# A change to a kernel

A Trainium2 kernel in raw Bass. Each change is traced through the code before it is run; then its result is given, and at the end why.

## The inputs

From the reference program:

~~~python
kernel_name = 'mk_decoder_postln_d1_seqx_r8_ee6d6b'
~~~

The reference program's inputs, by name, type and shape:

~~~text
x: float32 [2, 512, 128]
ctx_1024: float32 [2, 154, 128]
L0_attn_Wq: float32 [128, 128]
L0_attn_Wk: float32 [128, 128]
L0_attn_Wv: float32 [128, 128]
L0_attn_Wf: float32 [128, 16]
L0_attn_Wbet: float32 [128, 16]
L0_attn_Wo: float32 [128, 128]
L0_attn_delta: float32 [16]
L0_attn_lamb_params: float32 [128]
L0_attn_norm_weight: float32 [128]
L0_attn_gate_w1: float32 [128, 8]
L0_attn_gate_w2: float32 [8, 128]
L0_xattn_Wq: float32 [128, 128]
L0_xattn_bq: float32 [128]
L0_xattn_Wk: float32 [128, 128]
L0_xattn_bk: float32 [128]
L0_xattn_Wv: float32 [128, 128]
L0_xattn_bv: float32 [128]
L0_xattn_Wo: float32 [128, 128]
L0_xattn_bo: float32 [128]
L0_ffn_keys: float32 [16, 128]
L0_ffn_w1: float32 [16, 512, 128]
L0_ffn_b1: float32 [16, 512]
L0_ffn_w2: float32 [16, 128, 512]
L0_ffn_b2: float32 [16, 128]
L0_ffn_rw: float32 [16, 128]
L0_ffn_rb: float32 [16]
~~~

## The kernel

This version passes the check below. Parts that the changes do not touch are left out, as marked.

~~~python
from contextlib import ExitStack
import concourse.bass as bass
from concourse import mybir
F32 = mybir.dt.float32
F32R = mybir.dt.float32r
U32 = mybir.dt.uint32
ALU = mybir.AluOpType
ACT = mybir.ActivationFunctionType
AX = mybir.AxisListType
P = 128
B, S, D = 2, 512, 128
H, DH = 16, 8
TB = S // P
G = TB * H
C = 154
CR = C - P
NQ = H // 4
E, F = 16, 512
FC = F // P
TOPK = 4
LAMBDA_LOWER = 0.25
L2_EPS = 1e-6
NORM_EPS = 1e-5
SM_SCALE = DH ** -0.5
LNEXP = "natural_log_exp_and_others"
GELU_SET = "gelu_and_others"
def bc(ap, axis, n):
    v = ap.unsqueeze(axis)
    shape = list(v.shape)
    shape[axis] = n
    return v.broadcast_to(tuple(shape))
def decoder_layer(nc, xTok, xT, ctxT, wqkv, wsmall, gw2, wo, cols, rowsb, xw, keysrw, b2, w1T, w2T, b1T, consts, out):
    ctx = ExitStack()
    with ctx:
        def sb(name, shape, dt=F32):
            return ctx.enter_context(nc.sbuf_tensor(name, shape, dt))
        def sem(name):
            return ctx.enter_context(nc.semaphore(name))
        def f(ap):
            return ap.bitcast(F32)
        PS = ctx.enter_context(nc.psum_tensor("PS", [P, 8, 512], F32))
        epst = sb("epst", [P, 2])
        x_sb = sb("x_sb", [P, B, TB, D])
        xT_sb = sb("xT_sb", [P, B, S])
        ctxT_sb = sb("ctxT_sb", [P, B, C])
        wqkv_sb = sb("wqkv_sb", [P, 3, D])
# ... lines 47 to 57 left out
        rb_row = rows_sb[:, 3 * D:3 * D + E]
        ident = const_sb[:, 0:P]
        headones = const_sb[:, P:2 * P]
        sel = const_sb[:, 2 * P:2 * P + DH * P].rearrange("p (j n) -> p j n", j=DH)
# ... lines 62 to 76 left out
        KS = sb("KS", [P, B, NQ, 4, C], F32R)
# ... lines 78 to 91 left out
        M = sb("M", [P, DH, DH + 1, G])
        U = Akk[:].rearrange("p k (j g) -> p k j g", g=G)
# ... lines 94 to 108 left out
        QS = sb("QS", [P, NQ, S], F32R)
# ... lines 110 to 130 left out
        w1H = sb("w1H", [P, 2, F], F32R)
        w1L = sb("w1L", [P, 2, F], F32R)
        w1_sb = wrep[:, 0, :, :].rearrange("p j n -> p (j n)").rearrange("p (k n) -> p k n", k=2)
        w2_sb = wrep[:, 1, :, :].rearrange("p j n -> p (j n)").rearrange("p (k c n) -> p k c n", k=2, c=FC)
        b1_sb = sb("b1_sb", [P, 2, FC])
        fin = x_sb
        scratch = Pt[:].rearrange("p r s -> p (r s)")
        kx = scratch[:, 0:NQ * B * C].rearrange("p (q n) -> p q n", q=NQ)
        vx = scratch[:, NQ * B * C:NQ * B * C + 2 * B * D].rearrange("p (k b n) -> p k b n", k=2, b=B)
        kE = scratch[:, 4 * S - E:]
        scratch = Osb[:].rearrange("p q s -> p (q s)")
        kxS = scratch[:, 0:NQ * B * C].bitcast(F32R).rearrange("p (q n) -> p q n", q=NQ)
        ctxR = scratch[:, NQ * B * C:NQ * B * C + B * 4 * 32].rearrange("p (b a n) -> p b a n", b=B, a=4)
        softtmp = scratch[:, 4 * S - D:]
        names = """ld_first ld_attn ld_late kk_free pool_set wrepv_ready w3_ready ctxR_ready lamb_abs lamb_ln lamb_ready wrep_ready
        k_ready q_ready zb_ready zf_ready gh_ready g2_ready ksum_ready ksq_ready kcp_ready ghc_ready beta_ready
        f_ready gate_ready qsq_ready qcp_ready kinv_ready qinv_ready kvec_ready qss_ready qn_ready
        rep_ready rep_used eliminated zeros_ready kk_ready tr_ready m_ready solved qsT_ready okv_ready oT_ready og_ready
        ogsq_ready ogms_ready ogr_ready attn_ready attny_ready stats_ready rstd_ready x1_ready x1T_ready x1T_sb
        xq_ready qh_ready ql_ready ms_ready mx_ready nmx_ready nm_ready mh_ready qm_ready sc_ready p_ready pv_done
        ox_sb xt_ready on_ready onT_ready onT_sb xy_ready x2_ready x2T_ready x2H_ready x2L_ready lg_ready xsq_ready
        w4_diff w4_ready g_ready gT_ready gT_sb acc_in_ready acc_init keysq_ready key_ready kE_sb kx_ready kx_sb
        vx_ready vx_sb rc_ready ks_ready v_ready cE_ready kxS_ready pool_rows factor_row ws_ready gslot_ready
        dve_chain act_chain pool_chain h_ready gelu_ready y_ready acc_done out_done fin_ready"""
        s = {n: sem(n) for n in names.split()}
        ld_w1 = [sem(f"ld_w1_{i}") for i in range(2)]
        ld_w2 = [sem(f"ld_w2_{i}") for i in range(2)]
        ld_b1 = [sem(f"ld_b1_{i}") for i in range(2)]
        wh_ready = [sem(f"wh_ready_{i}") for i in range(2)]
        block = ctx.enter_context(nc.Block())
        N_FIRST, N_ATTN, N_LATE = 5, 12, 6
        FIRST = ["k", "q", "ksum", "zb", "zf", ("rep", 0), ("rep", 1), "gh", ("rep", 2), ("rep", 3), ("rep", 4), "g2",
                 ("rep", 5), ("rep", 6), ("rep", 7), ("rep", 8), ("rep", 9)]
        FRONT = (FIRST + [("tr", 0), ("tr", 1)]
                 + [item for m in range(2, 8) for item in (("rep", m + 8), ("tr", m))],
                 FIRST + [("tr", m) for m in range(4)] + [("rep", DH + 2), ("rep", DH + 3)]
                 + [("tr", m) for m in range(4, 8)] + [("rep", n) for n in range(DH + 4, 2 * DH)])
        def front_bank(b, item):
            return FRONT[b].index(item) % 4
        def front_read(item, b):
            if isinstance(item, tuple):
                kind, n = item
                return ("rep_used", 16 * b + n + 1) if kind == "rep" else ("m_ready", 8 * b + n + 1)
            return {"q": "qcp_ready", "k": "kcp_ready", "zb": "beta_ready", "zf": "f_ready", "ksum": "kinv_ready",
                    "gh": "ghc_ready", "g2": "gate_ready"}[item], b + 1
        def h_bank(b, n):
            return n % 2 if b == 0 else (0, 1, 6, 7)[n % 4]
        def y_bank(u):
            return 2 + u % 2
        TAIL = dict(solutions=21, head_outputs=22, head_squares=25, attn_projection=27, x1_rows=29,
                    x1_transposes=31, cross_queries=32, score_maxima=34, maxima=42, scores=44, head_rows=47,
                    norm_transposes=48, cross_projection=49, x2_rows=51, x2_transposes=53, logits=54,
                    weigh=55, gate_transposes=58, bias_rows=59)
        GATES_0 = 3
        POOL_ROW, POOL_COLUMNS = 5, 4
        def update_rows(engine, scratch, k, i0, i1, step, halves=(0, 1), signal="pool_rows"):
            ni, nj = i1 - i0, DH + 1 - i0
            upd = scratch[:, 0:ni * nj * G].rearrange("p (i j g) -> p i j g", i=ni, j=nj)
            if 0 in halves:
                step(engine.tensor_tensor(upd, bc(M[:, k, i0:i1, :], 2, nj), bc(U[:, k, i0 - 1:, :], 1, ni), ALU.mult))
            if 1 in halves:
                step(engine.tensor_tensor(M[:, i0:i1, i0:, :], M[:, i0:i1, i0:, :], upd, ALU.subtract), signal)
        @block.sync
        def _(sp):
            for n, (dst, src) in enumerate((
                    (wqkv_sb[:], wqkv), (xT_sb[:, 0], xT[:, 0]), (wsmall_sb[:], wsmall), (cols_sb[:], cols),
                    (const_sb[:, 0:2 * P], consts[:, 0:2 * P]), (gw2_sb[:], gw2), (rows_sb[:, 0:D], rowsb[0]),
                    (ctxT_sb[:], ctxT), (xT_sb[:, 1], xT[:, 1]), (const_sb[:, 2 * P:], consts[:, 2 * P:]),
                    (x_sb[:], xTok), (wo_sb[:], wo))):
                sp.dma_start(dst, src).then_inc(s["ld_first" if n < N_FIRST else "ld_attn"], 16)
            for dst, src in ((rows_sb[:, D:2 * D], rowsb[1]), (rows_sb[:, 2 * D:3 * D], rowsb[2]),
                             (rows_sb[:, 3 * D:], rowsb[3]), (xw_sb, xw), (keysrw_sb, keysrw), (b2_sb, b2)):
                sp.dma_start(dst[:], src).then_inc(s["ld_late"], 16)
            def of(t, e, names):
                return t[e] if isinstance(e, int) else t[bass.ds(e, 1)].rearrange(f"o p {names} -> (o p) {names}")
            def first_weights(k, e, done):
                sp.wait_ge(s["ws_ready"], done)
                sp.dma_start(w1_sb[:, k, :], of(w1T, e, "n")).then_inc(ld_w1[k], 16)
            def second_weights(k, e, done, gelus):
                sp.wait_ge(s["gelu_ready"], gelus)
                sp.dma_start(b1_sb[:, k, :], of(b1T, e, "n")).then_inc(ld_b1[k], 16)
                sp.wait_ge(s["y_ready"], done)
                sp.dma_start(w2_sb[:, k, :, :], of(w2T, e, "c n")).then_inc(ld_w2[k], 16)
            def loop_weights(b, i, k):
                second_weights(k, sp.snap(i * 2 + k), sp.snap(i * 2 + (E * b + k - 1)),
                               sp.snap(i * (2 * FC) + FC * (E * b + k - 1)))
                first_weights(k, sp.snap(i * 2 + (k + 2)), sp.snap(i * 2 + (E * b + k + 1)))
            sp.wait_ge(s["rep_used"], 24)
            for k in range(2):
                sp.dma_start(w1_sb[:, k, :], w1T[k]).then_inc(ld_w1[k], 16)
                sp.dma_start(b1_sb[:, k, :], b1T[k]).then_inc(ld_b1[k], 16)
            for k in range(2):
                first_weights(k, 2 + k, 1 + k)
            sp.wait_ge(s["rep_used"], 32)
            for k in range(2):
                sp.dma_start(w2_sb[:, k, :, :], w2T[k]).then_inc(ld_w2[k], 16)
            with sp.Fori(1, E // 2 - 1) as i:
                for k in range(2):
                    loop_weights(0, i, k)
            for k in range(2):
                second_weights(k, E - 2 + k, E - 3 + k, FC * (E - 3 + k))
                first_weights(k, k, E - 1 + k)
            with sp.Fori(0, E // 2 - 1) as i:
                for k in range(2):
                    loop_weights(1, i, k)
            for k in range(2):
                second_weights(k, E - 2 + k, 2 * E - 3 + k, FC * (2 * E - 3 + k))
            for b in range(B):
                sp.wait_ge(s["fin_ready"], TB * (b + 1))
                sp.dma_start(out[:, b], fin[:, b]).then_inc(s["out_done"], 16)
            sp.wait_ge(s["out_done"], 16 * B)
        @block.tensor
        def _(pe):
            mm = nc.tensor.matmul
            def inc(ins, name):
                ins.then_inc(s[name], 1)
            def front(b, item):
                n = FRONT[b].index(item)
                bank = n % 4
                before = FRONT[b][bank:n:4]
                if before:
                    name, value = front_read(before[-1], b)
                    pe.wait_ge(s[name], value)
                elif b:
                    name, value = front_read(FRONT[b - 1][bank::4][-1], b - 1)
                    pe.wait_ge(s[name], value)
                xt = xT_sb[:, b, :]
                o = PS[:, bank, :]
                if item == "q":
                    for t in range(TB):
                        last = mm(o[:, t * P:(t + 1) * P], xt[:, t * P:(t + 1) * P], wq, start=True, stop=True)
                    inc(last, "q_ready")
                elif item == "k":
                    inc(mm(o, wqkv_sb[:, 1, :], xt, start=True, stop=True), "k_ready")
                elif item == "zb":
                    inc(mm(o, wfb[:, 1, :], xt, start=True, stop=True), "zb_ready")
                elif item == "zf":
                    inc(mm(o, wfb[:, 0, :], xt, start=True, stop=True), "zf_ready")
                elif item == "ksum":
                    pe.wait_ge(s["ksq_ready"], b + 1)
                    inc(mm(o, headones, sq, start=True, stop=True), "ksum_ready")
                elif item == "gh":
                    inc(mm(o[0:DH, :], gw1, xt, start=True, stop=True), "gh_ready")
                elif item == "g2":
                    pe.wait_ge(s["ghc_ready"], b + 1)
                    inc(mm(o, gw2_sb[:], gateh, start=True, stop=True), "g2_ready")
                elif item[0] == "rep":
                    kv, j = divmod(item[1], DH)
                    if (b, item) == (0, ("rep", DH)):
                        pe.wait_ge(s["wrepv_ready"], 1)
                    inc(mm(o, wrep[:, kv, j, :], xt, start=True, stop=True), "rep_ready")
                else:
                    half, t = divmod(item[1], TB)
                    pe.wait_ge(s["kk_ready"], DH * b + 4 * (half + 1))
                    for jj in range(4):
                        last = nc.tensor.transpose(o[:, jj * P:(jj + 1) * P],
                                                   Akk[:, 4 * half + jj, t * P:(t + 1) * P], ident)
                    inc(last, "tr_ready")
            def solutions(b):
                pe.wait_ge(s["solved"], b + 1)
                for t in range(TB):
                    last = nc.tensor.transpose(PS[:, 4, t * P:(t + 1) * P], xsol[:, t * P:(t + 1) * P], ident)
                inc(last, "qsT_ready")
            def head_outputs(b, js):
                for j in js:
                    pe.wait_ge(s["okv_ready"], DH * b + j + 1)
                    last = mm(PS[:, 5, :], sel[:, j, :], Akv[:, j, :], start=(j == 0), stop=(j == DH - 1))
                if j == DH - 1:
                    inc(last, "oT_ready")
            def head_squares(b):
                pe.wait_ge(s["ogsq_ready"], b + 1)
                inc(mm(PS[:, 6, :], headones, osq[:], start=True, stop=True), "ogms_ready")
            def attn_projection(b):
                pe.wait_ge(s["attn_ready"], b + 1)
                for t in range(TB):
                    last = mm(PS[:, 7, t * P:(t + 1) * P], attn[:, t * P:(t + 1) * P], wo_sb[:],
                              start=True, stop=True)
                inc(last, "attny_ready")
            def x1_transposes(b):
                pe.wait_ge(s["x1_ready"], TB * (b + 1))
                for t in range(TB):
                    last = nc.tensor.transpose(PS[:, 4, t * P:(t + 1) * P], x1[:, t, :], ident)
                inc(last, "x1T_ready")
            def cross_queries(b):
                pe.wait_ge(s["x1T_sb"], b + 1)
                for qd in (1, 2, 3, 0):
                    inc(mm(PS[0:96, 4 + qd, :], w3[:, 0, qd, :, :].rearrange("p r n -> p (r n)"), x1T[:],
                           start=True, stop=True), "xq_ready")
            def score_maxima(b, ns):
                for n in ns:
                    t, qd = divmod(n, NQ)
                    if n < 2:
                        pe.wait_ge(s["ql_ready"], NQ * (b + 1))
                    else:
                        pe.wait_ge(s["mx_ready"], NQ * TB * b + n - 1)
                    for k in range(2):
                        last = mm(PS[:, 4 + 2 * (n % 2) + k, 0:2 * C], QS[0:96, qd, t * P:(t + 1) * P],
                                  KS[0:96, b, qd, 2 * k:2 * k + 2, :].rearrange("p h c -> p (h c)"),
                                  start=True, stop=True)
                    inc(last, "ms_ready")
            def maxima_transposes(b):
                pe.wait_ge(s["nmx_ready"], b + 1)
                for t in range(TB):
                    last = nc.tensor.transpose(PS[:, 4, t * P:(t + 1) * P], nmx[:, t, :], ident)
                inc(last, "nm_ready")
            def scores(b, i):
                qd, st = divmod(i, 5)
                if i < 2:
                    pe.wait_ge(s["qm_ready"], b + 1)
                else:
                    pe.wait_ge(s["p_ready"], 20 * b + i - 1)
                keys = Kr[:, b, qd, :, :].rearrange("p a n -> p (a n)") if st == 0 else KS[:, b, qd, st - 1, 0:P]
                inc(mm(PS[:, 6 + i % 2, :], keys, QS[:, qd, :], start=True, stop=True), "sc_ready")
            def values(b, i):
                qd, st = divmod(i, 5)
# ... lines 346 to 348 left out
                if st == 0:
                    last = mm(PS[:, 4 + qd % 2, :], Vr[:, b, qd, :, :].rearrange("p a n -> p (a n)"),
                              Pt[:, i % 4, :], start=True, stop=False, skip_group_check=True)
                else:
                    a = st - 1
                    last = mm(PS[32 * a:32 * a + 32, 4 + qd % 2, :], Vm[:, b, 4 * qd + a, :], Pt[:, i % 4, :],
                              start=False, stop=True, tile_position=(0, 32 * a), skip_group_check=True)
                inc(last, "pv_done")
            def cross_step(b, i):
                values(b, i)
                if i < 18:
                    scores(b, i + 2)
            def head_rows(b):
                for t in range(TB):
                    pe.wait_ge(s["ox_sb"], NQ * (b + 1))
                    for qd in range(NQ):
                        last = nc.tensor.transpose(PS[:, 4 + t, qd * P:(qd + 1) * P],
                                                   Osb[:, qd, t * P:(t + 1) * P], ident)
                    inc(last, "xt_ready")
            def norm_transposes(b):
                pe.wait_ge(s["on_ready"], b + 1)
                for t in range(TB):
                    last = nc.tensor.transpose(
                        PS[:, 4, t * P:(t + 1) * P],
                        On[:, t * H:(t + 1) * H, :].rearrange("p h k -> p (h k)"), ident)
                inc(last, "onT_ready")
            def cross_projection(b):
                pe.wait_ge(s["onT_sb"], b + 1)
                for t in range(TB):
                    last = mm(PS[:, 5, t * P:(t + 1) * P], OnT[:, t * P:(t + 1) * P], xwo, start=True, stop=True)
                inc(last, "xy_ready")
            def x2_transposes(b):
                pe.wait_ge(s["x2_ready"], TB * (b + 1))
                for t in range(TB):
                    last = nc.tensor.transpose(PS[:, 6, t * P:(t + 1) * P], x2[:, b, t, :], ident)
                inc(last, "x2T_ready")
            def logits(b):
                pe.wait_ge(s["rc_ready"], 1)
                pe.wait_ge(s["x2L_ready"], b + 1)
                for t in range(TB):
                    o, blk = PS[:, 7, t * E:(t + 1) * E], slice(t * P, (t + 1) * P)
                    mm(o, x2H[:, b, blk], rcH[:], start=True, stop=False)
                    mm(o, x2H[:, b, blk], rcL[:], start=False, stop=False)
                    last = mm(o, x2L[:, b, blk], rcH[:], start=False, stop=True)
                inc(last, "lg_ready")
            def gate_transposes(b):
                pe.wait_ge(s["g_ready"], b + 1)
                for t in range(TB):
                    last = nc.tensor.transpose(PS[0:E, 4, t * P:(t + 1) * P], gates[:, b * TB + t, :], ident)
                inc(last, "gT_ready")
            def bias_rows(b):
                pe.wait_ge(s["gT_sb"], b + 1)
                for t in range(TB):
                    last = mm(PS[:, 5, t * P:(t + 1) * P], gatesT[:, t * P:(t + 1) * P], b2_sb[:], start=True, stop=True)
                inc(last, "acc_in_ready")
            def setup():
                pe.wait_ge(s["ld_late"], 16 * N_LATE)
                pe.wait_ge(s["w3_ready"], 1)
                pe.wait_ge(s["keysq_ready"], 1)
                inc(mm(PS[:, 4, 0:E], onesq[:], keysq[:], start=True, stop=True), "key_ready")
                pe.wait_ge(s["ctxR_ready"], 1)
                for b in range(B):
                    mm(PS[:, 5, b * D:(b + 1) * D], ctxT_sb[:, b, 0:P], xwv, start=True, stop=True)
                    last = mm(PS[:, 5, (B + b) * D:(B + b + 1) * D], ctxR[:, b, :, :].rearrange("p a n -> p (a n)"),
                              xwv, start=True, stop=True)
                inc(last, "vx_ready")
                for qd in range(NQ):
                    if qd >= 2:
                        pe.wait_ge(s["kx_sb"], qd - 1)
                    inc(mm(PS[0:96, 6 + qd % 2, 0:B * C], w3[:, 1, qd, :, :].rearrange("p r n -> p (r n)"),
                           ctxT_sb[:].rearrange("p b c -> p (b c)"), start=True, stop=True), "kx_ready")
                pe.wait_ge(s["kE_sb"], 1)
                pe.wait_ge(s["kx_sb"], NQ)
            def up_chunk(b, u, c, r=0):
                k, n = u % 2, FC * u + c
                if c == 0:
                    pe.wait_ge(s["ws_ready"], r + (E * b + u + 1))
                if b == 0 and n >= 2 or b == 1 and n < 2:
                    pe.wait_ge(s["gelu_ready"], FC * E * b + n - 1)
                elif b == 1 and n >= 4:
                    pe.wait_ge(s["gelu_ready"], r * FC + (FC * E * b + n - 3))
                o, blk = PS[:, h_bank(b, n), :], slice(c * P, (c + 1) * P)
                mm(o, w1H[:, k, blk], x2H[:, b, :], start=True, stop=False)
                mm(o, w1H[:, k, blk], x2L[:, b, :], start=False, stop=False)
                inc(mm(o, w1L[:, k, blk], x2H[:, b, :], start=False, stop=True), "h_ready")
            def down_block(b, u, t, r=0):
                if t == 0:
                    pe.wait_ge(ld_w2[u % 2], r * 8 + 16 * ((E * b + u) // 2 + 1))
                    pe.wait_ge(s["gelu_ready"], r * FC + FC * (E * b + u + 1))
                    if E * b + u >= 2:
                        pe.wait_ge(s["acc_done"], r * TB + TB * (E * b + u - 1))
                for c in range(FC):
                    last = mm(PS[:, y_bank(u), t * P:(t + 1) * P], hid[:, u % 2, c, t * P:(t + 1) * P],
                              w2_sb[:, u % 2, c, :], start=(c == 0), stop=(c == FC - 1))
                if t == TB - 1:
                    inc(last, "y_ready")
            pe.wait_ge(s["zeros_ready"], 1)
            for _ in range(3):
                mm(PS[:, 7, :], zeros[:, 0:P], zeros, start=True, stop=True)
            pe.wait_ge(s["ld_first"], 16 * N_FIRST)
            pe.wait_ge(s["wrep_ready"], 1)
            for item in FRONT[0][:5]:
                front(0, item)
            pe.wait_ge(s["wrep_ready"], 2)
            for item in FRONT[0][5:11]:
                front(0, item)
            pe.wait_ge(s["ld_attn"], 16 * (N_ATTN - N_FIRST))
            for item in FRONT[0][11:]:
                front(0, item)
            setup()
            for item in ("k", "q", "ksum", "zb", "zf", "gh", "g2"):
                front(1, item)
            pe.wait_ge(s["eliminated"], 1)
            for n in range(3):
                front(1, ("rep", n))
            solutions(0)
            head_outputs(0, range(DH))
            front(1, ("rep", 3))
            head_squares(0)
            front(1, ("rep", 4))
            front(1, ("rep", 5))
            attn_projection(0)
            front(1, ("rep", 6))
            x1_transposes(0)
            cross_queries(0)
            front(1, ("rep", 7))
            front(1, ("rep", 8))
            front(1, ("tr", 0))
            pe.wait_ge(s["ks_ready"], 1)
            score_maxima(0, range(NQ * TB))
            maxima_transposes(0)
            front(1, ("rep", 9))
            front(1, ("rep", 10))
            pe.wait_ge(s["v_ready"], 1)
            early = {0: ("tr", 1), 1: ("tr", 2), 3: ("tr", 3), 5: ("rep", 11), 7: ("tr", 4),
                     8: ("tr", 5), 10: ("tr", 6), 11: ("tr", 7), 15: ("rep", 12), 17: ("rep", 13)}
            scores(0, 0)
            scores(0, 1)
            for i in range(20):
                cross_step(0, i)
                if i in early:
                    front(1, early[i])
            head_rows(0)
            norm_transposes(0)
            cross_projection(0)
            front(1, ("rep", 14))
            front(1, ("rep", 15))
            x2_transposes(0)
            logits(0)
            pe.wait_ge(s["rep_used"], 31)
            pe.wait_ge(s["m_ready"], 16)
            for c in range(FC):
                up_chunk(0, 0, c)
            pe.wait_ge(s["rep_used"], 32)
            tail = {TAIL["solutions"]: [solutions], TAIL["head_outputs"]: [lambda b: head_outputs(b, range(0, 4))],
                    TAIL["head_outputs"] + 1: [lambda b: head_outputs(b, range(4, DH))],
                    TAIL["head_squares"]: [head_squares], TAIL["attn_projection"]: [attn_projection],
                    TAIL["x1_transposes"]: [x1_transposes], TAIL["cross_queries"]: [cross_queries],
                    TAIL["maxima"]: [maxima_transposes], TAIL["head_rows"]: [head_rows],
                    TAIL["norm_transposes"]: [norm_transposes], TAIL["cross_projection"]: [cross_projection],
                    TAIL["x2_transposes"]: [x2_transposes], TAIL["logits"]: [logits],
                    TAIL["gate_transposes"]: [gate_transposes], TAIL["bias_rows"]: [bias_rows]}
            for q in range(E * FC):
                if q == GATES_0:
                    gate_transposes(0)
                if q == GATES_0 + 1:
                    bias_rows(0)
                u, c = divmod(q + FC, FC)
                if q == TAIL["scores"]:
                    scores(1, 0)
                    scores(1, 1)
                    down_block(0, u - 1, 0)
                    for i in range(20):
                        cross_step(1, i)
                        if i in (1, 11):
                            down_block(0, u - 1, 1 + i // 10)
                        if i in (4, 9):
                            up_chunk(0, u, i // 5)
                if not 0 <= q - TAIL["scores"] < 2:
                    up_chunk(*divmod(u, E), c)
                if q == TAIL["scores"]:
                    down_block(0, u - 1, 3)
                if not 0 <= q - TAIL["scores"] < FC:
                    down_block(0, u - 1, c)
                for part in tail.get(q, ()):
                    part(1)
                if 0 <= q - TAIL["score_maxima"] < 8:
                    score_maxima(1, range(2 * (q - TAIL["score_maxima"]), 2 * (q - TAIL["score_maxima"]) + 2))
            with pe.Fori(0, E - 2, 2) as r:
                for u in (0, 1):
                    for c in range(FC):
                        up_chunk(1, u + 1, c, r)
                        down_block(1, u, c, r)
            for c in range(FC):
                up_chunk(1, E - 1, c)
                down_block(1, E - 2, c)
            for t in range(TB):
                down_block(1, E - 1, t)
        @block.scalar
        def _(act):
            A = nc.scalar.activation
            count = {}
            def step(ins, name="act_chain"):
                ins.then_inc(s[name], 1)
                count[name] = count.get(name, 0) + 1
                act.wait_ge(s[name], count[name])
            def copy(dst, src, name):
                step(nc.scalar.copy(dst, src), name)
            def norm_tables(norm):
                nc.scalar.preload_act_table_set(LNEXP)
                norm(1)
            def rsqrt(dst, src, name, scale=1.0, eps=L2_EPS):
                step(A(dst, src, ACT.Ln, bias=epst[:, 0:1] if eps == L2_EPS else epst[:, 1:2], scale=scale))
                step(A(dst, dst, ACT.Exp, scale=-0.5), name)
            def query_norms(b):
                act.wait_ge(s["qss_ready"], b + 1)
                rsqrt(qinv[:], qss[:], "qinv_ready")
            def front(b):
                bank = {x: PS[:, front_bank(b, x), :] for x in FRONT[b]}
                act.wait_ge(s["k_ready"], b + 1)
                step(A(sq, bank["k"], ACT.Square), "ksq_ready")
                if b:
                    act.wait_ge(s["kk_free"], b)
                copy(kbeta, bank["k"], "kcp_ready")
                act.wait_ge(s["q_ready"], b + 1)
                step(A(qsq, bank["q"], ACT.Square), "qsq_ready")
                act.wait_ge(s["ksum_ready"], b + 1)
                rsqrt(kinv, bank["ksum"], "kinv_ready")
                copy(qtok, bank["q"], "qcp_ready")
                if b == 0:
                    query_norms(b)
                act.wait_ge(s["zb_ready"], b + 1)
                step(A(beta, bank["zb"], ACT.Sigmoid), "beta_ready")
                act.wait_ge(s["zf_ready"], b + 1)
                step(A(fgt[:], bank["zf"], ACT.Sigmoid, bias=delta_col), "f_ready")
                act.wait_ge(s["gh_ready"], b + 1)
                copy(gateh, bank["gh"][0:DH, :], "ghc_ready")
                act.wait_ge(s["g2_ready"], b + 1)
                step(A(gateT[:, b, :], bank["g2"], ACT.Sigmoid), "gate_ready")
                nc.scalar.preload_act_table_set(LNEXP)
            def states(b, ms):
                for m in ms:
                    half, t = divmod(m, TB)
                    act.wait_ge(s["tr_ready"], 2 * TB * b + m + 1)
                    copy(M[:, :, 4 * half:4 * half + 4, t * H:(t + 1) * H].rearrange("p i j h -> p j h i"),
                         PS[:, front_bank(b, ("tr", m)), :].rearrange("p (j h i) -> p j h i", j=4, h=H), "m_ready")
            def head_squares(b):
                act.wait_ge(s["og_ready"], b + 1)
                step(A(osq[:], og[:], ACT.Square), "ogsq_ready")
            def head_norms(b):
                act.wait_ge(s["ogms_ready"], b + 1)
                rsqrt(orr[:], PS[:, 6, :], "ogr_ready", scale=1.0 / DH, eps=NORM_EPS)
            def layer_rstd(n):
                act.wait_ge(s["stats_ready"], n)
                rsqrt(rstd[:], mv[:, :, 1], "rstd_ready", eps=NORM_EPS)
            def x1_columns(b):
                act.wait_ge(s["x1T_ready"], b + 1)
                copy(x1T[:], PS[:, 4, :], "x1T_sb")
            def cross_queries(b):
                for n, qd in enumerate((1, 2, 3, 0)):
                    act.wait_ge(s["xq_ready"], NQ * b + n + 1)
                    step(A(QS[0:96, qd, :], PS[0:96, 4 + qd, :], ACT.Identity, bias=cols_sb[0:96, 3 + qd:4 + qd]),
                         "qh_ready")
            def maxima(b):
                act.wait_ge(s["nm_ready"], b + 1)
                act.wait_ge(s["v_ready"], B)
                copy(mh[96:P, :], PS[96:P, 4, :], "mh_ready")
            def exps(b, i):
                act.wait_ge(s["sc_ready"], 20 * b + i + 1)
                if i >= 4:
                    act.wait_ge(s["pv_done"], 20 * b + i - 3)
                step(A(Pt[:, i % 4, :], PS[:, 6 + i % 2, :], ACT.Exp, scale=SM_SCALE), "p_ready")
            def norm_columns(b):
                act.wait_ge(s["onT_ready"], b + 1)
                copy(OnT[:], PS[:, 4, :], "onT_sb")
            def token_squares(b):
                act.wait_ge(s["x2_ready"], TB * (b + 1))
                for t in range(TB):
                    step(A(osq[:, t * P:(t + 1) * P], x2[:, b, t, :], ACT.Square, accum_out=xsq[:, t:t + 1]),
                         "xsq_ready")
            def x2_columns(b):
                act.wait_ge(s["x2T_ready"], b + 1)
                copy(x2H[:, b, :], PS[:, 6, :], "x2H_ready")
            def top_weights(b):
                act.wait_ge(s["w4_diff"], b + 1)
                step(A(w4[:], w4[:], ACT.Exp), "w4_ready")
            def gate_columns(b):
                act.wait_ge(s["gT_ready"], b + 1)
                copy(gatesT, PS[0:E, 4, :], "gT_sb")
# ... lines 638 to 648 left out
            act.wait_ge(s["ld_first"], 16 * N_FIRST)
            front(0)
            act.wait_ge(s["ld_attn"], 16 * (N_ATTN - N_FIRST))
            step(A(softtmp, lamb_row, ACT.Abs))
            step(A(softtmp, softtmp, ACT.Exp, scale=-1.0))
            step(A(softtmp, softtmp, ACT.Ln, bias=1.0), "lamb_ln")
            act.wait_ge(s["ld_late"], 16 * N_LATE)
            step(A(keysq[:], keysrw_sb[:, 0, :], ACT.Square), "keysq_ready")
            states(0, range(8))
            act.wait_ge(s["key_ready"], 1)
            copy(kE, PS[:, 4, 0:E], "kE_sb")
            act.wait_ge(s["vx_ready"], 1)
            copy(vx.rearrange("p k b n -> p (k b n)"), PS[:, 5, :], "vx_sb")
            for qd in range(NQ):
                act.wait_ge(s["kx_ready"], qd + 1)
                step(A(kx[0:96, qd, :], PS[0:96, 6 + qd % 2, 0:B * C], ACT.Identity,
                       bias=cols_sb[0:96, 3 + NQ + qd:4 + NQ + qd]), "kx_sb")
            front(1)
            act.wait_ge(s["kxS_ready"], 1)
            for b in range(B):
                for qd in range(NQ):
                    for a in range(4):
                        A(KS[:, b, qd, a, :], f(kxS[:, qd, b * C:(b + 1) * C]), ACT.Copy,
                          scale=hmask[:, qd, a:a + 1]).then_inc(s["act_chain"], 1)
                        count["act_chain"] += 1
                act.wait_ge(s["act_chain"], count["act_chain"])
                copy(Kr[:, b, :, :, 0:CR].rearrange("p q a n -> p (q a) n"),
                     f(KS[:, b, :, :, P:C]).rearrange("p q a n -> p (q a) n"), "ks_ready")
            query_norms(1)
            head_squares(0)
            head_norms(0)
            layer_rstd(1)
            x1_columns(0)
            cross_queries(0)
            states(1, range(1))
            maxima(0)
            for i in range(20):
                exps(0, i)
            norm_columns(0)
            layer_rstd(2)
            x2_columns(0)
            token_squares(0)
            top_weights(0)
            for c in range(FC):
                gelu_chunk(0, 0, c)
            tail = {TAIL["head_squares"] - 2: [head_squares], TAIL["head_squares"]: [lambda b: norm_tables(head_norms)],
                    TAIL["x1_rows"]: [lambda b: norm_tables(lambda b: layer_rstd(3))], TAIL["x1_transposes"]: [x1_columns],
                    TAIL["cross_queries"]: [cross_queries], TAIL["maxima"]: [maxima],
                    TAIL["norm_transposes"]: [norm_columns],
                    TAIL["x2_rows"]: [lambda b: norm_tables(lambda b: layer_rstd(4))], TAIL["x2_transposes"]: [x2_columns, token_squares],
                    TAIL["weigh"]: [top_weights], TAIL["gate_transposes"]: [gate_columns]}
            for q in range(E * FC):
                u, c = divmod(q + FC, FC)
                if q == GATES_0:
                    gate_columns(0)
                if q == TAIL["scores"]:
                    for i in range(20):
                        exps(1, i)
                gelu_chunk(*divmod(u, E), c)
                for part in tail.get(q, ()):
                    part(1)
            norm_tables(lambda b: layer_rstd(5))
            nc.scalar.preload_act_table_set(GELU_SET)
            with act.Fori(0, E - 2, 2) as r:
                for u in (1, 2):
                    for c in range(FC):
                        gelu_chunk(1, u, c, r)
# ... lines 716 to 722 left out
            def step(ins, name="pool_chain"):
                ins.then_inc(s[name], 1)
                count[name] = count.get(name, 0) + 1
                pool.wait_ge(s[name], count[name])
# ... lines 727 to 777 left out
                def chunks(w):
                    return w[:, k, :].rearrange("p (c n) -> p c n", c=FC)
# ... lines 780 to 791 left out
        def _(dve):
            V = nc.vector
            count = {}
            def step(ins, name="dve_chain"):
                ins.then_inc(s[name], 1)
                count[name] = count.get(name, 0) + 1
                dve.wait_ge(s[name], count[name])
            def emit(ins, name="dve_chain"):
                ins.then_inc(s[name], 1)
                count[name] = count.get(name, 0) + 1
            def tt(o, a, c, op, name="dve_chain"):
                step(V.tensor_tensor(o, a, c, op), name)
            def flat(ap):
                return ap.rearrange("p t d -> p (t d)")
            def layer_stats(src=res):
                for t in range(TB):
                    (step if t == TB - 1 else emit)(V.bn_stats(stats[:, t, :], src[:, t, :]))
                for t in range(TB):
                    last = V.bn_aggr(mv[:, t, :], stats[:, t, :])
                step(last, "stats_ready")
            def normalise(dst, signal, src=res):
                dve.wait_ge(s["rstd_ready"], count["stats_ready"])
                for t in range(TB):
                    (step if t == TB - 1 else emit)(
                        V.tensor_scalar(dst[:, t, :], src[:, t, :], mv[:, t, 0:1], rstd[:, t:t + 1],
                                        ALU.subtract, ALU.mult), signal)
# ... lines 818 to 827 left out
            def scan(b, n):
                j = n % DH
                dve.wait_ge(s["rep_ready"], 16 * b + n + 1)
                tt(prod, (kc if n < DH else kbeta)[:], PS[:, front_bank(b, ("rep", n)), :], ALU.mult, "rep_used")
                name = "kk_ready" if n < DH else "kk_free" if n == 2 * DH - 1 else "dve_chain"
                step(V.tensor_tensor_scan((Akk if n < DH else Akv)[:, j, :], fgt[:], prod, 0.0,
                                          ALU.mult, ALU.add), name)
            def state(b, m):
                half, t = divmod(m, TB)
                dve.wait_ge(s["tr_ready"], 2 * TB * b + m + 1)
                V.tensor_copy(M[:, :, 4 * half:4 * half + 4, t * H:(t + 1) * H].rearrange("p i j h -> p j h i"),
                              PS[:, front_bank(b, ("tr", m)), :].rearrange("p (j h i) -> p j h i", j=4, h=H)).then_inc(
                                  s["m_ready"], 1)
                dve.wait_ge(s["m_ready"], 2 * TB * b + m + 1)
            def right_sides(b):
                dve.wait_ge(s["qinv_ready"], b + 1)
                dve.wait_ge(s["qcp_ready"], b + 1)
                tt(M[:, :, DH, :].rearrange("p i g -> p g i"), qtok.rearrange("p (g i) -> p g i", i=DH),
                   bc(qinv[:], 2, DH), ALU.mult, "qn_ready")
            def diagonal(b):
                dve.wait_ge(s["m_ready"], 8 * (b + 1))
                dve.wait_ge(s["lamb_ready"], 1)
                Md = M[:].rearrange("p i j g -> p (i j) g")[:, 0:DH * (DH + 1):DH + 2, :].rearrange(
                    "p i (t h) -> p i t h", t=TB)
                tt(Md, Md, bc(lamb[:].rearrange("p (h i) -> p i h", h=H), 2, TB), ALU.add)
            def eliminate(b, k, parts=range(5)):
                n = DH - 1 - k
                if (b, k) == (0, POOL_COLUMNS):
                    dve.wait_ge(s["pool_rows"], POOL_COLUMNS)
                if 0 in parts:
                    step(V.reciprocal(rpiv[:], M[:, k, k, :]), "eliminated" if k == DH - 1 else "dve_chain")
                    tt(U[:, k, k:, :], M[:, k, k + 1:, :], bc(rpiv[:], 1, n + 1), ALU.mult,
                       "factor_row" if b == 0 and k < POOL_COLUMNS else "dve_chain")
                end = POOL_ROW if b == 0 and k < POOL_COLUMNS else DH
                cut = k + 1 + ((end - k - 1) // 2 if end - k - 1 >= 4 else end - k - 1)
                for part, i0, i1 in ((1, k + 1, cut), (3, cut, end)):
                    if i1 > i0:
                        update_rows(V, tmp[:], k, i0, i1, step, [p - part for p in parts], "dve_chain")
            def substitute(b):
                y = U[:, :, DH - 1, :]
                for j in range(DH - 1, 0, -1):
                    upd = tmp[:, 0:j * G].rearrange("p (i g) -> p i g", i=j)
                    tt(upd, U[:, 0:j, j - 1, :], bc(y[:, j, :], 1, j), ALU.mult)
                    tt(y[:, 0:j, :], y[:, 0:j, :], upd, ALU.subtract)
                step(V.tensor_copy(xsol[:].rearrange("p (g i) -> p i g", i=DH), y), "solved")
            def outputs(b):
                dve.wait_ge(s["qsT_ready"], b + 1)
                for j in range(DH):
                    emit(V.tensor_tensor(Akv[:, j, :], Akv[:, j, :], PS[:, 4, :], ALU.mult), "okv_ready")
            def gated(b):
                dve.wait_ge(s["oT_ready"], b + 1)
                dve.wait_ge(s["gate_ready"], b + 1)
                tt(og[:], PS[:, 5, :], gateT[:, b, :], ALU.mult, "og_ready")
            def head_normed(b):
                dve.wait_ge(s["ogr_ready"], b + 1)
                step(V.scalar_tensor_tensor(attn[:], og[:], normw_col, orr[:], ALU.mult, ALU.mult), "attn_ready")
            def attn_residual(b):
                dve.wait_ge(s["attny_ready"], b + 1)
                tt(flat(res[:]), flat(x_sb[:, b]), PS[:, 7, :], ALU.add)
                layer_stats()
            def x1_rows(b):
                normalise(x1, "x1_ready")
                tt(x1b, x1, bc(bo_row, 1, TB), ALU.add)
            def cross_queries(b):
                for n, qd in enumerate((1, 2, 3, 0)):
                    dve.wait_ge(s["qh_ready"], NQ * b + n + 1)
                    step(V.scalar_tensor_tensor(QS[64:96, qd, :], PS[64:96, 4 + qd, :], cols_sb[64:96, 3 + qd:4 + qd],
                                                f(QS[64:96, qd, :]), ALU.add, ALU.subtract), "ql_ready")
            def score_maxima(b, ns):
                for n in ns:
                    t, qd = divmod(n, NQ)
                    dve.wait_ge(s["ms_ready"], NQ * TB * b + n + 1)
                    k = 4 + 2 * (n % 2)
                    heads = nmx[:, t, 96 + 8 * qd:100 + 8 * qd].rearrange("p (k h) -> p k h", k=2)
                    tile = PS[:, k:k + 2, 0:2 * C].rearrange("p k (h c) -> p k h c", h=2)
                    (step if n == NQ * TB - 1 else emit)(
                        V.tensor_reduce(heads, tile, AX.X, ALU.max, negate=True), "mx_ready")
                if n < NQ * TB - 1:
                    return
                m = nmx[:, :, 96:].rearrange("p t (q n) -> p t q n", n=8)
                step(V.tensor_copy(m[:, :, :, 4:8], m[:, :, :, 0:4]), "nmx_ready")
            def maxima(b):
                dve.wait_ge(s["mh_ready"], b + 1)
                step(V.scalar_tensor_tensor(mh[96:P, :], f(mh[96:P, :]), lowneg_col[96:P], PS[96:P, 4, :],
                                            ALU.mult, ALU.add))
                step(V.tensor_copy(QS[96:P, :, :], bc(f(mh[96:P, :]), 1, NQ)), "qm_ready")
            def head_sums(b, qd):
                dve.wait_ge(s["pv_done"], 20 * b + 5 * (qd + 1))
                step(V.tensor_copy(Osb[:, qd, :], PS[:, 4 + qd % 2, :]), "ox_sb")
            def head_rows(b):
                dve.wait_ge(s["xt_ready"], TB * (b + 1))
                T = PS[:, 4:8, :].rearrange("p t (h w) -> p (t h) w", w=32)
                step(V.reciprocal(rden[:], T[:, :, DH]))
                tt(On, T[:, :, 0:DH], bc(rden[:], 2, DH), ALU.mult, "on_ready")
            def cross_residual(b):
                dve.wait_ge(s["xy_ready"], b + 1)
                tt(flat(res[:]), flat(x1b), PS[:, 5, :], ALU.add)
                layer_stats()
            def x2_rows(b):
                normalise(x2[:, b], "x2_ready")
            def x2_low(b):
                dve.wait_ge(s["x2H_ready"], b + 1)
                tt(x2L[:, b, :], PS[:, 6, :], f(x2H[:, b, :]), ALU.subtract, "x2L_ready")
# ... lines 931 to 951 left out
            def start_sums(b):
                dve.wait_ge(s["acc_in_ready"], b + 1)
                tt(flat(acc[:, b]), flat(x2[:, b]), PS[:, 5, :], ALU.add, "acc_init")
            def accumulate(b, u, gate, r=0):
                dve.wait_ge(s["y_ready"], r + (E * b + u + 1))
                for t in range(TB):
                    V.scalar_tensor_tensor(acc[:, b, t, :], PS[:, y_bank(u), t * P:(t + 1) * P],
                                           gate[:, t:t + 1], acc[:, b, t, :], ALU.mult, ALU.add).then_inc(
                                               s["acc_done"], 1)
# ... lines 961 to 963 left out
                 "wrep_ready")
            step(V.tensor_copy(wrep[:, 0, :, :].rearrange("p j (h i) -> p j h i", h=H),
                               bc(wqkv_sb[:, 1, :].rearrange("p (h j) -> p j h", h=H), 3, DH)), "wrep_ready")
            key_vectors(0)
            for n in range(DH):
                scan(0, n)
            right_sides(0)
            for n in range(DH, 2 * DH):
                scan(0, n)
            diagonal(0)
            for k in range(DH):
                eliminate(0, k)
            substitute(0)
            outputs(0)
            key_vectors(1)
            scan(1, 0)
            gated(0)
            scan(1, 1)
            scan(1, 2)
            head_normed(0)
            scan(1, 3)
            attn_residual(0)
            x1_rows(0)
            for n in range(4, 7):
                scan(1, n)
            cross_queries(0)
            score_maxima(0, range(NQ * TB))
            scan(1, 7)
            maxima(0)
            right_sides(1)
            scan(1, 8)
            scan(1, 9)
            state(1, 1)
            state(1, 2)
            head_sums(0, 0)
            scan(1, 10)
            state(1, 3)
            scan(1, 11)
            head_sums(0, 1)
            for m in range(4, 8):
                state(1, m)
            head_sums(0, 2)
            diagonal(1)
            eliminate(1, 0, (0, 1))
            head_sums(0, 3)
            scan(1, 12)
            head_rows(0)
            scan(1, 13)
            eliminate(1, 0, (2,))
            cross_residual(0)
            x2_rows(0)
            scan(1, 14)
            x2_low(0)
            scan(1, 15)
            eliminate(1, 0, (3,))
            choose(0)
            eliminate(1, 0, (4,))
            weigh(0)
            tail = {0: [lambda b: eliminate(b, 1), lambda b: start_sums(0)], 4: [lambda b: eliminate(b, 2)],
                    8: [lambda b: eliminate(b, 3), lambda b: eliminate(b, 4)],
                    12: [lambda b: eliminate(b, 5), lambda b: eliminate(b, 6), lambda b: eliminate(b, 7)]}
            tail |= {16: [substitute], TAIL["solutions"]: [outputs], TAIL["head_outputs"] + 1: [gated],
                    TAIL["head_squares"]: [head_normed], TAIL["attn_projection"]: [attn_residual],
                    TAIL["x1_rows"]: [x1_rows], TAIL["cross_queries"]: [cross_queries], TAIL["maxima"]: [maxima],
                    TAIL["head_rows"]: [head_rows], TAIL["cross_projection"]: [cross_residual],
                    TAIL["x2_rows"]: [x2_rows], TAIL["x2_transposes"]: [x2_low], TAIL["logits"]: [choose],
                    TAIL["weigh"]: [weigh], TAIL["bias_rows"]: [start_sums]}
            for q in range(E * FC):
                if q % FC == FC - 1:
                    if q >= FC:
                        dve.wait_ge(s["acc_done"], TB * (q // FC))
                    accumulate(0, q // FC, gates[:, 0:TB, q // FC])
                for part in tail.get(q, ()):
                    part(1)
                if 0 <= q - TAIL["score_maxima"] < 8:
                    score_maxima(1, range(2 * (q - TAIL["score_maxima"]), 2 * (q - TAIL["score_maxima"]) + 2))
                if q == TAIL["scores"]:
                    for qd in range(NQ):
                        head_sums(1, qd)
# ... lines 1043 to 1049 left out
            def output(b):
                dve.wait_ge(s["acc_done"], TB * E * (b + 1))
                layer_stats(acc[:, b])
                normalise(fin[:, b], "fin_ready", acc[:, b])
# ... lines 1054 to 1058 left out
_OUTS = [((B, S, D), "float32")]
def kernel(**inputs):
# ... lines 1061 to 1064 left out
    def w(name):
        return a["L0_" + name]
    def token_blocks(v):
        return v.reshape(B, TB, P, D).transpose(2, 0, 1, 3)
# ... lines 1069 to 1073 left out
    cols[0:96, 3:3 + NQ] = np.tile(w("xattn_bq").reshape(NQ, 32).T, (3, 1))
    cols[0:96, 3 + NQ:] = np.tile(w("xattn_bk").reshape(NQ, 32).T, (3, 1))
# ... lines 1076 to 1106 left out
    t = {k: nc.dram_tensor(f"in_{k}", v.shape, F32, kind="ExternalInput").ap() for k, v in arrays.items()}
    out = nc.dram_tensor("out", (B, S, D), F32, kind="ExternalOutput").ap()
# ... lines 1109 to 1114 left out
~~~

## The check

Each version is built for the chip and then run in the instruction-level simulator with its race detector on. The run must end, and the outputs must be finite and agree with the reference within bounds. A version can fail by a data race, a semaphore race, a deadlock, NaN or inf, wrong values, a read of memory that it has not written, or a refusal by the build. The simulator fills memory that was never written with NaN and refuses most reads of bytes that still belong to an earlier tile.

## Change 1, to the kernel above

~~~diff
--- before.py
+++ after.py
@@ -160,10 +160,10 @@
         block = ctx.enter_context(nc.Block())
         N_FIRST, N_ATTN, N_LATE = 5, 12, 6
         FIRST = ["k", "q", "ksum", "zb", "zf", ("rep", 0), ("rep", 1), "gh", ("rep", 2), ("rep", 3), ("rep", 4), "g2",
-                 ("rep", 5), ("rep", 6), ("rep", 7), ("rep", 8), ("rep", 9)]
-        FRONT = (FIRST + [("tr", 0), ("tr", 1)]
+                 ("rep", 5), ("rep", 6)]
+        FRONT = (FIRST + [("rep", 7), ("rep", 8), ("rep", 9), ("tr", 0), ("tr", 1)]
                  + [item for m in range(2, 8) for item in (("rep", m + 8), ("tr", m))],
-                 FIRST + [("tr", m) for m in range(4)] + [("rep", DH + 2), ("rep", DH + 3)]
+                 FIRST + [("tr", m) for m in range(4)] + [("rep", n) for n in range(7, DH + 4)]
                  + [("tr", m) for m in range(4, 8)] + [("rep", n) for n in range(DH + 4, 2 * DH)])
         def front_bank(b, item):
             return FRONT[b].index(item) % 4
@@ -178,10 +178,10 @@
         def y_bank(u):
             return 2 + u % 2
         TAIL = dict(solutions=21, head_outputs=22, head_squares=25, attn_projection=27, x1_rows=29,
-                    x1_transposes=31, cross_queries=32, score_maxima=34, maxima=42, scores=44, head_rows=47,
+                    x1_transposes=31, cross_queries=32, score_maxima=33, maxima=41, scores=44, head_rows=47,
                     norm_transposes=48, cross_projection=49, x2_rows=51, x2_transposes=53, logits=54,
                     weigh=55, gate_transposes=58, bias_rows=59)
-        GATES_0 = 3
+        GATES_0 = 1
         POOL_ROW, POOL_COLUMNS = 5, 4
         def update_rows(engine, scratch, k, i0, i1, step, halves=(0, 1), signal="pool_rows"):
             ni, nj = i1 - i0, DH + 1 - i0
@@ -244,6 +244,9 @@
             mm = nc.tensor.matmul
             def inc(ins, name):
                 ins.then_inc(s[name], 1)
+            def keep_warm(bank, n):
+                for _ in range(n):
+                    mm(PS[:, bank, :], ident, xT_sb[:, 0, :], start=True, stop=True)
             def front(b, item):
                 n = FRONT[b].index(item)
                 bank = n % 4
@@ -471,17 +474,20 @@
             front(1, ("rep", 6))
             x1_transposes(0)
             cross_queries(0)
-            front(1, ("rep", 7))
-            front(1, ("rep", 8))
             front(1, ("tr", 0))
+            front(1, ("tr", 1))
             pe.wait_ge(s["ks_ready"], 1)
-            score_maxima(0, range(NQ * TB))
+            early = {1: ("tr", 2), 3: ("tr", 3), 6: ("rep", 7), 8: ("rep", 8), 11: ("rep", 9)}
+            for n in range(NQ * TB):
+                score_maxima(0, (n,))
+                if n in early:
+                    front(1, early[n])
             maxima_transposes(0)
-            front(1, ("rep", 9))
             front(1, ("rep", 10))
+            keep_warm(5, 1)
             pe.wait_ge(s["v_ready"], 1)
-            early = {0: ("tr", 1), 1: ("tr", 2), 3: ("tr", 3), 5: ("rep", 11), 7: ("tr", 4),
-                     8: ("tr", 5), 10: ("tr", 6), 11: ("tr", 7), 15: ("rep", 12), 17: ("rep", 13)}
+            early = {1: ("rep", 11), 3: ("tr", 4), 4: ("tr", 5), 8: ("tr", 6), 9: ("tr", 7), 12: ("rep", 12),
+                     13: ("rep", 13), 17: ("rep", 14)}
             scores(0, 0)
             scores(0, 1)
             for i in range(20):
@@ -491,7 +497,6 @@
             head_rows(0)
             norm_transposes(0)
             cross_projection(0)
-            front(1, ("rep", 14))
             front(1, ("rep", 15))
             x2_transposes(0)
             logits(0)
@@ -520,10 +525,10 @@
                     down_block(0, u - 1, 0)
                     for i in range(20):
                         cross_step(1, i)
-                        if i in (1, 11):
+                        if i in (8, 18):
                             down_block(0, u - 1, 1 + i // 10)
-                        if i in (4, 9):
-                            up_chunk(0, u, i // 5)
+                        if i in (3, 13):
+                            up_chunk(0, u, i // 10)
                 if not 0 <= q - TAIL["scores"] < 2:
                     up_chunk(*divmod(u, E), c)
                 if q == TAIL["scores"]:
@@ -680,7 +685,7 @@
             layer_rstd(1)
             x1_columns(0)
             cross_queries(0)
-            states(1, range(1))
+            states(1, range(4))
             maxima(0)
             for i in range(20):
                 exps(0, i)
@@ -993,15 +998,14 @@
             right_sides(1)
             scan(1, 8)
             scan(1, 9)
-            state(1, 1)
-            state(1, 2)
             head_sums(0, 0)
             scan(1, 10)
-            state(1, 3)
             scan(1, 11)
+            state(1, 4)
+            state(1, 5)
             head_sums(0, 1)
-            for m in range(4, 8):
-                state(1, m)
+            state(1, 6)
+            state(1, 7)
             head_sums(0, 2)
             diagonal(1)
             eliminate(1, 0, (0, 1))
~~~

### Trace

1. Hunks in order.
 - FIRST loses rep7 to rep9. FRONT[0] gets them back at once, and FRONT[1] takes rep7 to rep11 after tr0 to tr3. This touches PSUM banks 0-3 and the waits of `front`.
 - TAIL: score_maxima 34→33, maxima 42→41. GATES_0 3→1 (banks 4-7; g_ready, gT_sb, acc_in_ready).
 - New `keep_warm`.
 - PE, batch 0 tail of the front: tr0 and tr1 before the maxima; tr2, tr3, rep7, rep8, rep9 among them; then rep10, keep_warm(5,1) and a new `early`; rep14 moves inside the loop.
 - PE, batch 1 cross loop: down blocks at i=8,18, up chunks at i=3,13.
 - ACT: states(1, range(4)) instead of range(1).
 - DVE: state 1-3 removed; 4-7 placed around scan 11 and head_sums(0,1).

2. FRONT by number. FIRST now has 14 items (0 k, 1 q, 2 ksum, 3 zb, 4 zf, 5 rep0, 6 rep1, 7 gh, 8 rep2, 9 rep3, 10 rep4, 11 g2, 12 rep5, 13 rep6). FRONT[0] is the same 31-item list as before: rep7 to rep9 at 14-16, tr0 17, tr1 18, up to tr7 at 30. FRONT[1]: tr0-3 at 14-17, rep7-11 at 18-22, tr4-7 at 23-26, rep12-15 at 27-30. All 24 distinct rep and tr items appear. Batch 1's front banks for k to g2 do not move.

3. Does PE issue order agree with list order within a bank? Issue order: k q ksum zb zf gh g2 rep0..6 tr0 tr1 tr2 tr3 rep7 rep8 rep9 rep10 rep11 tr4 tr5 tr6 tr7 rep12 rep13 rep14 rep15. Bank 0: k, zf, rep2, rep5, tr2, rep9, tr5, rep13. Bank 1: q, rep0, rep3, rep6, tr3, rep10, tr6, rep14. Bank 2: ksum, rep1, rep4, tr0, rep7, rep11, tr7, rep15. Bank 3: zb, gh, g2, tr1, rep8, tr4, rep12. Each follows issue order, so `before[-1]` is the true last user and its reader's count is awaited. No bank is overwritten or hit by two engines at once.

4. Deadlock through the maxima?
 - tr0 waits rep_used ≥ 16+4+1=21 and kk_ready ≥ 12. DVE does scans 4-6 before `cross_queries(0)`.
 - tr1 waits gate_ready ≥ 2, raised by ACT front(1), which comes earlier.
 - tr2 (after n=1) waits rep_used 22 and tr3 (n=3) waits 23; scans 5 and 6 precede DVE's score_maxima.
 - rep7 (n=6) waits m_ready 9, rep8 (n=8) waits 10, rep9 (n=11) waits 11, rep10 waits 12. All four come from ACT `states(1, range(4))`, which needs only tr_ready 9-12.
 
 Those ACT steps precede `maxima(0)`, whose nm_ready comes after n=15, so no cycle forms. DVE's scan 7 follows all sixteen reductions, and rep7 is out by then.

5. Deadlock in the cross loop, following DVE's order: scan 7, maxima, right_sides, scans 8 and 9, head_sums 0.
 - i=1: rep11 waits rep_used 24 (scan 7). i=3: tr4 waits 25 (scan 8) and kk_ready 16 (scan 7). i=4: tr5 waits 26 (scan 9), after values(4) has given pv_done 5.
 - head_sums(0,0) then passes, and scans 10 and 11 follow. i=8: tr6 waits 27. i=9: tr7 waits 28. States 4 and 5 use tr_ready 13 and 14, already issued.
 - values(9) gives pv_done 10 for head_sums(0,1). States 6 and 7 use 15 and 16.
 - i=12: rep12 waits m_ready 13. i=13: rep13 waits 14. i=17: rep14 waits 15; state 6 stands before head_sums(0,2), which needs only pv_done 15 from i=14. rep15 waits 16.
 - scan 12, head_rows, scan 13, scan 14 and scan 15 each find their rep issued.
 
 The lines opening `values` are partly left out; ox_sb counts up to 2 are served in this order. The order has no cycle.

6. m_ready is raised by ACT (9-12) and DVE (13-16): can they swap? state(1,4) waits tr_ready 13. tr4 is issued by PE after rep10, which waited m_ready ≥ 12. So DVE's first increment follows ACT's fourth. ACT's own count is 8+4=12, matching the values. `diagonal` waits 16, which covers both engines.

7. M overlap. ACT writes columns 0:4; right_sides writes column DH. DVE's maxima(0) waits mh_ready, which ACT raises after state 3, so the two are ordered besides being disjoint. Batch 0's last M reads precede scans (1,0..3), which tr0 awaits through kk_ready 12. U aliases Akk, but its next write, eliminate(1,0), follows `dve.wait_ge(s["m_ready"], 8 * (b + 1))`, so no transpose loses its source.

8. keep_warm(5,1): `mm(PS[:, bank, :], ident, xT_sb[:, 0, :], ...)`. Bank 5's last reader is DVE's reduction at n=14; maxima_transposes waited nmx_ready, raised after n=15. The next user is PE's values with qd=1, opening with `start=True`; the Trainium skill's PSUM page says matmuls complete in program order. Meanwhile ACT and DVE read only banks 4, 6 and 7 and the front banks. xT_sb is declared F32, and consts is DMAed to const_sb from an F32 tensor on the sync queue; 512 columns fill one bank. xT_sb[:,0] arrived under ld_first. Whether a left-out line aliases xT_sb is not visible; no printed line writes it after the load.

9. SP reuse of wrep. `rep_used` ≥ 24 means scan (1,7) and hence rep7, the last kv=0 read; 32 means rep15. rep order is still ascending, so both waits still cover w1_sb and w2_sb.

10. GATES_0=1. PE q=1 waits g_ready; DVE's weigh(0) precedes its tail loop and needs top_weights, which ACT does before its loop. PE q=2 waits gT_sb, raised by ACT at q=1 after the gelu of q=0, whose matmuls PE issued at q=0. DVE start_sums at q=0 waits acc_in_ready from PE q=2; PE through q=2 needs no acc_done, since u<2. Bank 4's reader norm_columns and bank 5's cross_residual precede x2, the logits and g_ready. gatesT's backing is left out. This closes on the printed lines.

11. TAIL 33/41. cross_queries sits at q=32, and PE score_maxima at q=33 waits ql_ready 8, which follows ACT's qh. Pairs run q=33..40; n=14,15 at q=40 then nmx_ready, and transposes at q=41 follow. At q=39 PE issues the down block before the maxima, so DVE's accumulate gets y_ready 10 first. The three tail dictionaries have no colliding keys. maxima at 41 precedes scores at 44.

12. Batch 1 loop at q=44: u=12. `1 + i // 10` gives t=1 at i=8 and t=2 at i=18; t=0 and t=3 stand outside. `i // 10` gives c=0 at i=3 and c=1 at i=13. up_chunk(0,12,0) waits gelu_ready 47, and c=1 waits 48; ACT has done 4+44=48 before its exps. w1 for unit 12 needs gelu_ready ≥ 36, y_ready ≥ 9 and ws_ready ≥ 11 ahead of it on SP. Each chunk and block is issued once.

13. Weighing: banks, counts and queue orders all close. The riskiest access is keep_warm's write of bank 5 between the maxima and the values, closed by `pe.wait_ge(s["nmx_ready"], b + 1)`. The mixed m_ready increments are closed by rep10's wait of 12. The remaining doubt is hidden aliasing of xT_sb or gatesT. The forecast is a pass.

Verdict before the run: it passes the check (chance of passing: 87 in 100).

### Result

The version passed the check.

## Why change 1 passed

A near version deadlocked:

~~~text
DeadlockException: Deadlock detected!
simulate(): machine quiescent with 44 timeline(s) still parked — deadlock:
  core 0 I-1031: parked on SemWait { wait: SyncWait { sync_type: semaphore, id: 153, ant_name: Some("x1T_sb"), wait_mode: sem_ge_imm, wait_value: Some(2), wait_reg: None }, receive_overhead_ns: 29 }
  core 0 I-2075: parked on SemWait { wait: SyncWait { sync_type: semaphore, id: 154, ant_name: Some("xq_ready"), wait_mode: sem_ge_imm, wait_value: Some(5), wait_reg: None }, receive_overhead_ns: 8 }
[cut]
~~~

From that version to this one (the hunks that bear on the fault; 7 others are left out):

~~~diff
--- before.py
+++ after.py
@@ -178,9 +178,9 @@
         def y_bank(u):
             return 2 + u % 2
-        TAIL = dict(solutions=22, head_outputs=23, head_squares=26, attn_projection=28, x1_rows=30,
-                    x1_transposes=32, cross_queries=32, score_maxima=34, maxima=42, scores=44, head_rows=47,
+        TAIL = dict(solutions=21, head_outputs=22, head_squares=25, attn_projection=27, x1_rows=29,
+                    x1_transposes=31, cross_queries=32, score_maxima=33, maxima=41, scores=44, head_rows=47,
                     norm_transposes=48, cross_projection=49, x2_rows=51, x2_transposes=53, logits=54,
                     weigh=55, gate_transposes=58, bias_rows=59)
-        GATES_0 = 3
+        GATES_0 = 1
         POOL_ROW, POOL_COLUMNS = 5, 4
         def update_rows(engine, scratch, k, i0, i1, step, halves=(0, 1), signal="pool_rows"):
~~~

The easiest break is a key collision in `tail`. PE, ACT and DVE each build a Python dict keyed by `TAIL[...]` numbers, and a repeated key in a dict literal silently keeps only the later list. That rule comes from the code's Python.

The near version had `x1_transposes=32, cross_queries=32`. On PE, `TAIL["cross_queries"]: [cross_queries]` replaced `[x1_transposes]`. On ACT it replaced `[x1_columns]`, the only code that raises `x1T_sb`. Batch 0 had left `x1T_sb` at 1 and `xq_ready` at 4. PE's `pe.wait_ge(s["x1T_sb"], b + 1)` then wants 2, and ACT's first `cross_queries` wait, `NQ * b + n + 1`, wants 5. The message shows exactly these: I-1031 on `x1T_sb` ≥ 2 and I-2075 on `xq_ready` ≥ 5. Its text gives no engine names, but the waits match only those lines.

Here, as in the passing kernel, `x1_transposes=31, cross_queries=32` keeps both entries. The moved `maxima=41` is also free in all three dicts.

The added `keep_warm(5, 1)` is safe because `maxima_transposes` first waits `pe.wait_ge(s["nmx_ready"], b + 1)`, raised after the last reduction of bank 5. The next user of that bank is a later PE matmul with `start=True`. The skill's PSUM page states that matmuls complete in program order.

On a chip. No chip run of this version is shown, and a pass in the simulator leaves that open.

The trace in hindsight. The forecast was right. Step 11 closes the risk that the near version shows: "The three tail dictionaries have no colliding keys" holds, with PE at 31, 32, 41, ACT at 31, 32, 41 and DVE at 29, 32, 41 around the change. It asserts this without listing the keys. Steps 3 to 6 carry the reordered front: the four bank lists, the `m_ready` waits 9 to 16 and the `rep_used` waits 21 to 28 recount correctly. Step 5 leaned on the left-out opening of `values`, and steps 8 and 10 left the aliasing of `xT_sb` and the backing of `gatesT` open. The pass settles those for the simulator only.

To carry over. When stage numbers used as dict keys are shifted, list every engine's keys after the shift and check that none coincide, since a coinciding entry vanishes and its increments go with it.
